# A change to a kernel

A Trainium2 kernel in raw Bass. Each change is traced through the code before it is run; then its result is given, and at the end why.

## The inputs

From the reference program:

~~~python
kernel_name = 'mk_prb_d1_jaxref_r8_7be27f'
_drawn_inputs = setup_inputs
def setup_inputs(seed: int=0):
    np.random.seed(seed)
    _w = jnp.asarray
    def _L0_attn_setup():
        import jax, jax.numpy as jnp
        import numpy as np
        N, L, D_IN, H, HD, D_OUT = (4, 256, 128, 16, 64, 128)
        DIM = H * HD
        key = jax.random.key(seed)
        ks = jax.random.split(key, 5)
        s_in = 1.0 / np.sqrt(D_IN)
        s_d = 1.0 / np.sqrt(DIM)
        return {'data': jax.random.normal(ks[0], (N, L, D_IN), jnp.float32), 'W_qkv': jax.random.uniform(ks[1], (D_IN, 3 * DIM), jnp.float32, -s_in, s_in), 'b_qkv': jax.random.uniform(ks[2], (3 * DIM,), jnp.float32, -s_in, s_in), 'W_out': jax.random.uniform(ks[3], (DIM, D_OUT), jnp.float32, -s_d, s_d), 'b_out': jax.random.uniform(ks[4], (D_OUT,), jnp.float32, -s_d, s_d)}
    _L0_attn_in = _L0_attn_setup()
    def _L0_ffn_setup():
        import jax, jax.numpy as jnp
        import numpy as np
        from jax import lax
        T, B, I, M, O = (32, 64, 128, 128, 128)
        def _xavier(key, shape):
            fan_out, fan_in = shape
            limit = float(np.sqrt(6.0 / (fan_in + fan_out)))
            return jax.random.uniform(key, shape, jnp.float32, -limit, limit)
        key = jax.random.key(seed)
        ks = jax.random.split(key, 9)
        x = jax.random.normal(ks[0], (T, B, I), jnp.float32)
        return {'x': x, 'wf': _xavier(ks[1], (M, I)), 'uf': _xavier(ks[2], (M, M)), 'bf': jnp.zeros((M,), jnp.float32), 'wi': _xavier(ks[3], (M, I)), 'ui': _xavier(ks[4], (M, M)), 'bi': jnp.zeros((M,), jnp.float32), 'wc': _xavier(ks[5], (M, I)), 'uc': _xavier(ks[6], (M, M)), 'bc': jnp.zeros((M,), jnp.float32), 'wo': _xavier(ks[7], (O, I)), 'uo': _xavier(ks[8], (O, M)), 'bo': jnp.zeros((O,), jnp.float32), 'in_c': jnp.zeros((M,), jnp.float32)}
    _L0_ffn_in = _L0_ffn_setup()
    _d = {'L0_attn_data': _L0_attn_in['data'], 'L0_attn_W_qkv': _L0_attn_in['W_qkv'], 'L0_attn_b_qkv': _L0_attn_in['b_qkv'], 'L0_attn_W_out': _L0_attn_in['W_out'], 'L0_attn_b_out': _L0_attn_in['b_out'], 'L0_ffn_wf': _L0_ffn_in['wf'], 'L0_ffn_uf': _L0_ffn_in['uf'], 'L0_ffn_bf': _L0_ffn_in['bf'], 'L0_ffn_wi': _L0_ffn_in['wi'], 'L0_ffn_ui': _L0_ffn_in['ui'], 'L0_ffn_bi': _L0_ffn_in['bi'], 'L0_ffn_wc': _L0_ffn_in['wc'], 'L0_ffn_uc': _L0_ffn_in['uc'], 'L0_ffn_bc': _L0_ffn_in['bc'], 'L0_ffn_wo': _L0_ffn_in['wo'], 'L0_ffn_uo': _L0_ffn_in['uo'], 'L0_ffn_bo': _L0_ffn_in['bo'], 'L0_ffn_in_c': _L0_ffn_in['in_c']}
    _x0 = _d['L0_attn_data']
    _d['L0_attn_data'] = jax.random.normal(jax.random.fold_in(jax.random.key(seed), 1), (8, 512, 128), dtype=_x0.dtype)
    del _x0
    return _d
def setup_inputs(seed=0):
    import zlib
    import numpy as np
    out = dict(_drawn_inputs(seed))
    spreads = {'L0_ffn_bf': (0.0, 0.736),
     'L0_ffn_bi': (0.0, 0.698),
     'L0_ffn_bc': (0.0, 0.1),
     'L0_ffn_bo': (0.0, 0.1),
     'L0_ffn_in_c': (0.0, 0.8)}
    factors = {'L0_attn_W_qkv': 3.775, 'L0_attn_b_out': 3.666}
    for name, (base, spread) in spreads.items():
        noise = np.random.default_rng([zlib.crc32(name.encode()), seed]).standard_normal(out[name].shape)
        drawn = base * np.exp(spread * noise) if base else spread * noise
        out[name] = jnp.asarray(drawn.astype(out[name].dtype))
    for name, factor in factors.items():
        out[name] = (out[name] * factor).astype(out[name].dtype)
    return out
~~~

## The kernel

This version passes the check below. Parts that the changes do not touch are left out, as marked.

~~~python
import concourse.bass as bass
from concourse import mybir
from contextlib import ExitStack
def build_block(nc, data, W_qkv, b_qkv, W_out, b_out, wf, uf, bf, wi, ui, bi, wc, uc, bc, wo, uo, bo, in_c, out):
    f32 = mybir.dt.float32
    f32r = mybir.dt.float32r
    ALU = mybir.AluOpType
    ACT = mybir.ActivationFunctionType
    AX = mybir.AxisListType
    P = 128
    N, L, D = data.shape
    DIM = W_qkv.shape[1] // 3
    PAIRS = DIM // P
    HD = P // 2
    TB = L // P
    SCALE = float(HD) ** -0.5
    EPS = 1e-5
    HALVES = 2
    STRETCHES = PAIRS // 2
    BIASES = 3 * PAIRS + 6
    B_V, B_OUT, B_F, B_I, B_C, B_O, IN_C = 2 * PAIRS, 3 * PAIRS, 25, 26, 27, 28, 29
    OWN = [slice(0, HD), slice(HD, P)]
    AUX = [slice(0, 1), slice(HD, HD + 1)]
    W_PARTS = (2, 0, 1)
# ... lines 25 to 28 left out
    with ctx:
        def sb(name, shape, dt=f32):
            return ctx.enter_context(nc.sbuf_tensor(name, shape, dt))
        def sem(name):
            return ctx.enter_context(nc.semaphore(name))
# ... lines 34 to 39 left out
        XH = sb("XH", [P, N, L], f32r)
        XL = sb("XL", [P, N, L], f32r)
        WH = sb("WH", [P, 3 * DIM], f32r)
        WL = sb("WL", [P, 3 * DIM], f32r)
        WO = sb("WO", [P, PAIRS, D])
        VALL = sb("VALL", [P, TB, DIM])
        XSH = sb("XSH", [P, L], f32r)
        XSL = sb("XSL", [P, L], f32r)
        QH = sb("QH", [P, 4, L], f32r)
        QL = sb("QL", [P, 4, L], f32r)
        KH = sb("KH", [P, 4, L], f32r)
        KL = sb("KL", [P, 4, L], f32r)
        MROW = sb("MROW", [P, 2, L], f32r)
        ONEROW = sb("ONEROW", [P, P], f32r)
        PSUMK = sb("PSUMK", [P, 2, 2, L])
        R16 = sb("R16", [P, L // 32])
        RD = sb("RD", [P, 2, L])
        AT = sb("AT", [P, PAIRS, L])
        OT = sb("OT", [P, L])
        TG = sb("TG", [P, L])
        RES = sb("RES", [P, TB, D])
        gwH = sb("gwH", [P, 8, P], f32r)
        gwL = sb("gwL", [P, 8, P], f32r)
        DH = sb("DH", [P, L], f32r)
        DL = sb("DL", [P, L], f32r)
        NM = sb("NM", [P, HD])
        TM = sb("TM", [4 * TB, P])
# ... lines 67 to 78 left out
        st = ctx.enter_context(nc.psum_tensor("st", [P, 2, 2, L], f32))
        mx = ctx.enter_context(nc.psum_tensor("mx", [P, 2, L], f32))
        pv = ctx.enter_context(nc.psum_tensor("pv", [P, L], f32))
        misc = ctx.enter_context(nc.psum_tensor("misc", [P, L], f32))
# ... lines 83 to 87 left out
        GATES = (0, 2, 1)
# ... lines 89 to 99 left out
        bn_part, bn_done, std_done, rstd_done, xn_done, xt_done, xh_done, xl_done = (
            sem("bn_part"), sem("bn_done"), sem("std_done"), sem("rstd_done"), sem("xn_done"), sem("xt_done"),
            sem("xh_done"), sem("xl_done"))
        wh_done, wl_done = sem("wh_done"), sem("wl_done")
        state_kept, v_half, p_half = sem("state_kept"), sem("v_half"), sem("p_half")
# ... lines 105 to 107 left out
        q_done, k_done, v_done, den_done, o_done, tr_done = (
            sem("q_done"), sem("k_done"), sem("v_done"), sem("den_done"), sem("o_done"), sem("tr_done"))
        st_done, mx_done, pv_done = sem("st_done"), sem("mx_done"), sem("pv_done")
        v_evac, q_hi, k_hi, exp_done, pv_evac, o_evac = (
            sem("v_evac"), sem("q_hi"), sem("k_hi"), sem("exp_done"),
            sem("pv_evac"), sem("o_evac"))
        q_lo, k_lo, red_done, max_turned, tm_done, den_used, r16_done, rd_done, out_done = (
            sem("q_lo"), sem("k_lo"), sem("red_done"), sem("max_turned"), sem("tm_done"), sem("den_used"), sem("r16_done"),
            sem("rd_done"), sem("out_done"))
        sum_part, sum_done, norm_done, last_norm = sem("sum_part"), sem("sum_done"), sem("norm_done"), sem("last_norm")
        d_m = sem("d_m")
        d_xs, d_res, out_rows = sem("d_xs"), sem("d_res"), sem("out_rows")
        def wait(eng, s, value):
            if not (isinstance(value, int) and value <= 0):
                eng.wait_ge(s, value)
        def placed(n, j):
            return (STRETCHES * n + j + 1) * 32
        def batches(eng, step):
            step(0, True, False)
            with eng.Fori(1, N - 1) as n:
                step(n, False, False)
            step(N - 1, False, True)
        block = ctx.enter_context(nc.Block())
        @block.sync
        def _(sp):
# ... lines 133 to 143 left out
            def stage_x(n):
                sp.wait_ge(xl_done, 1 if isinstance(n, int) and n == 0 else N)
                sp.dma_start(XSH[:, :].bitcast(f32), XH[:, n, :].bitcast(f32)).then_inc(d_xs, 16)
                sp.dma_start(XSL[:, :].bitcast(f32), XL[:, n, :].bitcast(f32)).then_inc(d_xs, 16)
            def place_max(n, j):
                sp.wait_ge(tm_done, STRETCHES * n + j + 1)
                sp.sem_inc(passed_sp, 1)
                for h in range(2):
                    sp.dma_start(MROW[AUX[h], :, :].bitcast(f32).rearrange("p a (b j) -> p (a b) j", j=P),
                                 TM[2 * TB * h:2 * TB * h + 2 * TB, :]).then_inc(d_m, 16)
            stage_x(0)
            sp.wait_ge(pads_set, 4)
            place_max(0, 0)
            def step(n, first, last):
                for j in range(STRETCHES):
                    if j == 0 and not first:
                        sp.wait_ge(state_lo, N + 1)
                        sp.dma_start(RES[:, :, :], data_t[:, n - 1, :, :]).then_inc(d_res, 16)
                    if j == 1 and not last:
                        sp.wait_ge(v_done, 8 * n + 8)
                        sp.wait_ge(q_done, 8 * n + 8)
                        sp.wait_ge(k_done, 8 * n + 8)
                        sp.sem_inc(passed_sp, 1)
                        stage_x(n + 1)
                    if not (last and j == 3):
                        place_max(n, j + 1)
                    if j == 1 and not first:
                        sp.wait_ge(out_done, n)
                        sp.sem_inc(passed_sp, 1)
                        sp.dma_start(out_t[:, n - 1, :, :], RES[:, :, :]).then_inc(out_rows, 16)
                    if j == 3 and not first:
                        sp.wait_ge(out_rows, 16 * n)
                        sp.sem_inc(passed_sp, 1)
# ... lines 177 to 182 left out
        def _(pool):
# ... lines 184 to 196 left out
            def lo_weights(order):
                i = W_PARTS[order]
                pool.wait_ge(wh_done, order + 1)
                nc.gpsimd.tensor_tensor(WL[:, i * DIM:(i + 1) * DIM], W_raw[:, i * DIM:(i + 1) * DIM],
                                        WH[:, i * DIM:(i + 1) * DIM], ALU.subtract).then_inc(wl_done, 1)
            for order in range(3):
                lo_weights(order)
            def normalise(t, s):
                pool.wait_ge(rd_done, t + 1)
                pool.wait_ge(pv_evac, t + 1)
                nc.gpsimd.tensor_tensor(AT[:, s % PAIRS, :], AT[:, s % PAIRS, :], RD[:, s % 2, :],
                                        ALU.mult).then_inc(norm_done, 1)
            def first_sum(t, s):
                pool.wait_ge(exp_done, 4 * t + 2)
                wait(pool, den_done, t - 1)
                e = probs[:, s % 2, :, :, :]
                nc.gpsimd.tensor_tensor(PSUMK[:, s % 2, :, :], e[:, :, 0, :], e[:, :, 1, :], ALU.add).then_inc(sum_part, 1)
            def second_sum(t, s):
                pool.wait_ge(exp_done, 4 * t + 3)
                pool.wait_ge(sum_part, 2 * t + 1)
                nc.gpsimd.tensor_tensor(PSUMK[:, s % 2, :, :], PSUMK[:, s % 2, :, :], probs[:, s % 2, :, 2, :],
                                        ALU.add).then_inc(sum_part, 1)
            def third_sum(t, s):
                pool.wait_ge(exp_done, 4 * t + 4)
                pool.wait_ge(sum_part, 2 * t + 2)
                nc.gpsimd.tensor_tensor(PSUMK[:, s % 2, :, :], PSUMK[:, s % 2, :, :], probs[:, s % 2, :, 3, :],
                                        ALU.add).then_inc(sum_done, 1)
            def step(n, first, last):
                for j in range(STRETCHES):
                    s, t = 2 * j, 8 * n + 2 * j
                    if not (first and j == 0):
                        normalise(t - 1, s - 1)
                    for k in range(2):
                        first_sum(t + k, s + k)
                        second_sum(t + k, s + k)
                        third_sum(t + k, s + k)
                    normalise(t, s)
            batches(pool, step)
        @block.scalar
        def _(act):
            act.wait_ge(bias_tr, 1)
            nc.scalar.copy(bcol[:, 0:BIASES], misc[:, 0:BIASES]).then_inc(bias_col, 1)
            def deviation(n0, n1):
                act.wait_ge(bn_done, TB * n1)
                act.wait_ge(eps_set, 1)
                nc.scalar.activation(std[:, n0:n1, :], mv[:, n0:n1, :, 1], ACT.Sqrt, bias=epst[:, :]).then_inc(std_done, 1)
            def hi_x(n):
                act.wait_ge(xt_done, n + 1)
                nc.scalar.copy(XH[:, n, :], x_banks[n]).then_inc(xh_done, 1)
            def hi_weights(order):
                i = W_PARTS[order]
                act.wait_ge(ld_W[i], 16)
                nc.scalar.copy(WH[:, i * DIM:(i + 1) * DIM], W_raw[:, i * DIM:(i + 1) * DIM]).then_inc(wh_done, 1)
            def tanh_gate(s, k):
                g = GATES[k]
                act.wait_ge(gate_done, 3 * s + k + 1)
                nc.scalar.activation(tg if g == 2 else gate_banks[k], gate_banks[k], ACT.Tanh,
                                     bias=bcol[:, B_C:B_C + 1] if g == 2 else bhalf[:, g:g + 1],
                                     scale=1.0 if g == 2 else 0.5).then_inc(t_done, 1)
            def hi_state(step, source=misc[:, :]):
                act.wait_ge(state_done, step + 1)
                nc.scalar.copy(DH[:, :], source).then_inc(state_hi, 1)
            def keep_state(s):
                act.wait_ge(state_done, s + 2)
                nc.scalar.copy(state, misc[:, :]).then_inc(state_kept, 1)
            def tanh_h(n):
                act.wait_ge(h_done, n + 1)
                nc.scalar.activation(OT[:, :], misc[:, :], ACT.Tanh, bias=bcol[:, B_O:B_O + 1]).then_inc(ht_done, 1)
            def hi_q(t, s, source):
                act.wait_ge(q_done, t + 1)
                wait(act, st_done, 4 * t - 12)
                nc.scalar.activation(QH[:, s % 4, :], source, ACT.Identity,
                                     bias=bcol[:, s % PAIRS:s % PAIRS + 1]).then_inc(q_hi, 1)
            def hi_k(t, s, source):
                act.wait_ge(k_done, t + 1)
                wait(act, st_done, 4 * t - 12)
                nc.scalar.activation(KH[:, s % 4, :], source, ACT.Identity,
                                     bias=bcol[:, PAIRS + s % PAIRS:PAIRS + s % PAIRS + 1]).then_inc(k_hi, 1)
            def evac_v(projected, half, tb, source):
                act.wait_ge(v_done, projected)
                nc.scalar.copy(VALL[:, tb, half * L:(half + 1) * L], source).then_inc(v_evac, 1)
            def evac_pv(n, t, s):
                act.wait_ge(pv_done, t + 1)
                if s == 0:
                    wait(act, o_done, n)
                nc.scalar.copy(AT[:, s % PAIRS, :], value_banks[s % 2]).then_inc(pv_evac, 1)
            def exps(t, s, u):
                act.wait_ge(st_done, 4 * t + u + 1)
                if u == 0:
                    wait(act, pv_done, t - 1)
                    wait(act, sum_done, t - 1)
                nc.scalar.activation(probs[:, s % 2, :, u, :], st[:, u % 2, :, :], ACT.Exp,
                                     scale=SCALE).then_inc(exp_done, 1)
            deviation(0, 2)
            hi_weights(0)
# ... lines 292 to 294 left out
            hi_weights(2)
            for tb in range(TB):
                evac_v(tb + 1, 0, tb, first_v[tb])
            deviation(2, N)
            for s in range(3):
                hi_q(s, s, first_q[s])
                hi_k(s, s, first_k[s])
            for n in range(2, N):
                hi_x(n)
                if n >= 6:
                    k = n - 6
                    act.wait_ge(gw_tr, k + 1)
                    nc.scalar.mul(gwH[:, 4 * k:4 * k + 4, :], w_banks[k].rearrange("p (w m) -> p w m", m=P),
                                  0.5 if k else 1.0).then_inc(gw_hi, 1)
            hi_q(3, 3, first_q[3])
            hi_k(3, 3, first_k[3])
# ... lines 311 to 314 left out
            def evac_values(t, j):
                for k in range(2):
                    evac_v(6 + t, 1 if j < 2 else 0, 2 * (j % 2) + k, value_banks[k])
            def recur(s):
                for k in range(3):
                    tanh_gate(s, k)
            def step(n, first, last):
                for j in range(STRETCHES):
                    s, t = 2 * j, 8 * n + 2 * j
                    ahead = not (last and j >= 2)
                    if not (first and j == 0):
                        evac_pv(n, t - 1, s - 1)
                    exps(t, s, 0)
                    exps(t, s, 1)
                    exps(t, s, 2)
                    if first:
                        evac_values(t, j)
                    exps(t, s, 3)
                    if first:
                        recur(s)
                    for u in range(TB):
                        exps(t + 1, s + 1, u)
                    if first:
                        keep_state(s)
                        hi_state(s + 1)
                    if ahead:
                        if not first:
                            evac_values(t, j)
                        for k in range(2):
                            hi_q(t + 4 + k, s + 4 + k, q_banks[k])
                            hi_k(t + 4 + k, s + 4 + k, k_banks[k])
                    if first:
                        recur(s + 1)
                    if j == 0 and not first:
                        tanh_h(n - 1)
                    if last and j == 3:
                        tanh_h(N - 1)
                    if first:
                        keep_state(s + 1)
                        hi_state(s + 2)
# ... lines 355 to 358 left out
        def _(dve):
            nc.vector.memset(epst[:, :], EPS).then_inc(eps_set, 1)
            def moments(m):
                for k in range(2):
                    n = 2 * m + k
                    for b in range(TB):
                        nc.vector.bn_stats(stats[:, n, b, :], x_all[:, n, b, :]).then_inc(bn_part, 1)
                for k in range(2):
                    n = 2 * m + k
                    for b in range(TB):
                        dve.wait_ge(bn_part, TB * n + b + 1)
                        nc.vector.bn_aggr(mv[:, n, b, :], stats[:, n, b, :]).then_inc(bn_done, 1)
            def inverse_deviation(count, n0, n1):
                dve.wait_ge(std_done, count)
                nc.vector.reciprocal(rstd[:, n0:n1, :], std[:, n0:n1, :]).then_inc(rstd_done, 1)
            def standardise(n):
                dve.wait_ge(rstd_done, 1 if n < 2 else 2)
                wait(dve, xt_done, n - 3)
                for b in range(TB):
                    nc.vector.tensor_scalar(xn[n % 4][:, b, :], x_all[:, n, b, :], mv[:, n, b, 0:1], rstd[:, n, b:b + 1],
                                            ALU.subtract, ALU.mult).then_inc(xn_done, 1)
            def lo_x(n):
                dve.wait_ge(xh_done, n + 1)
                nc.vector.tensor_tensor(XL[:, n, :], x_banks[n], XH[:, n, :], ALU.subtract).then_inc(xl_done, 1)
            def lo_state(step, source=misc[:, :]):
                dve.wait_ge(state_hi, step + 1)
                nc.vector.tensor_tensor(DL[:, :], source, DH[:, :], ALU.subtract).then_inc(state_lo, 1)
            def forget(s):
                dve.wait_ge(t_done, 3 * s + 1)
                wait(dve, state_kept, s)
                nc.vector.scalar_tensor_tensor(tf, gate_banks[0], 1.0, state, ALU.add, ALU.mult).then_inc(ab_done, 1)
            def admit(s):
                dve.wait_ge(t_done, 3 * s + 3)
                nc.vector.scalar_tensor_tensor(misc[:, :], misc[:, :], 1.0, tg, ALU.add, ALU.mult).then_inc(ab_done, 1)
            def update(s):
                dve.wait_ge(ab_done, 2 * s + 2)
                nc.vector.scalar_tensor_tensor(misc[:, :], tf, 0.5, misc[:, :], ALU.mult, ALU.add).then_inc(state_done, 1)
            def lo_k(t, s, source):
                dve.wait_ge(k_hi, t + 1)
                nc.vector.scalar_tensor_tensor(KL[:, s % 4, :], source,
                                               bcol[:, PAIRS + s % PAIRS:PAIRS + s % PAIRS + 1],
                                               KH[:, s % 4, :], ALU.add, ALU.subtract).then_inc(k_lo, 1)
            def lo_q(t, s, source):
                dve.wait_ge(q_hi, t + 1)
                nc.vector.scalar_tensor_tensor(QL[:, s % 4, :], source, bcol[:, s % PAIRS:s % PAIRS + 1],
                                               QH[:, s % 4, :], ALU.add, ALU.subtract).then_inc(q_lo, 1)
            def maxima(t, s, b, turned=0):
                wait(dve, max_turned, turned)
                dve.wait_ge(mx_done, 4 * t + b + 1)
                nc.vector.tensor_reduce(NM[:, 0:4 * TB].rearrange("p (h a b) -> p h a b", h=2, a=2)[:, :, s % 2, b],
                                        mx[:, :, :], AX.X, ALU.max, negate=True).then_inc(red_done, 1)
            def take_max(count):
                dve.wait_ge(max_turned, count + 1)
                wait(dve, d_m, 32 * count)
                nc.vector.tensor_copy(TM[:, :], mx[0:4 * TB, 0, 0:P]).then_inc(tm_done, 1)
            def divisors(t, s, source):
                r = RD[:, s % 2, :]
                dve.wait_ge(den_done, t + 1)
                wait(dve, norm_done, t - 1)
                nc.vector.transpose(r, source).then_inc(den_used, 1)
                dve.wait_ge(den_used, t + 1)
                nc.vector.reciprocal(R16[:, :], r.rearrange("p (c j) -> p c j", j=32)[:, :, 0]).then_inc(r16_done, 1)
                dve.wait_ge(r16_done, t + 1)
                nc.vector.transpose(r.rearrange("p (c j) -> p c j", j=32),
                                    R16[:, :].unsqueeze(2).to_broadcast([P, L // 32, 32])).then_inc(rd_done, 1)
            def join(n, last=False):
                dve.wait_ge(o_done, n + 1)
                dve.wait_ge(ht_done, n + 1)
                nc.vector.scalar_tensor_tensor(OT[:, :], (mx[:, 0, :] if last else mx[:, 1, :]), bfin[:, :], OT[:, :], ALU.add,
                                               ALU.add).then_inc(o_evac, 1)
            def finish(n):
                dve.wait_ge(tr_done, n + 1)
                dve.wait_ge(d_res, 16 * n + 16)
                nc.vector.tensor_tensor(RES[:, :, :], misc[:, :].rearrange("p (b d) -> p b d", d=D), RES[:, :, :],
                                        ALU.add).then_inc(out_done, 1)
            def lo_gates(k):
                dve.wait_ge(gw_hi, k + 1)
                nc.vector.scalar_tensor_tensor(gwL[:, 4 * k:4 * k + 4, :],
                                               w_banks[k].rearrange("p (w m) -> p w m", m=P), 0.5 if k else 1.0,
                                               gwH[:, 4 * k:4 * k + 4, :], ALU.mult, ALU.subtract).then_inc(gw_lo, 1)
            dve.wait_ge(ld_x0, 16)
# ... lines 440 to 478 left out
            lo_state(0, state)
            def step(n, first, last):
                for j in range(STRETCHES):
                    s, t = 2 * j, 8 * n + 2 * j
                    ahead = not (last and j >= 2)
                    coming = not (last and j == 3)
                    if coming:
                        maxima(t + 2, s + 2, 0, STRETCHES * n + j + 1)
                        for b in range(1, TB):
                            maxima(t + 2, s + 2, b)
                    if first:
                        forget(s)
                        admit(s)
                        update(s)
                    if coming:
                        for b in range(TB - 1):
                            maxima(t + 3, s + 3, b)
                    if first:
                        lo_state(s + 1)
                    if coming:
                        maxima(t + 3, s + 3, 3)
                    if ahead:
                        for k in range(2):
                            lo_q(t + 4 + k, s + 4 + k, q_banks[k])
                            lo_k(t + 4 + k, s + 4 + k, k_banks[k])
                    if first:
                        forget(s + 1)
                        admit(s + 1)
                    if j == 0 and not first:
                        join(n - 1)
                    if j == 1 and not first:
                        finish(n - 1)
                    if coming:
                        take_max(STRETCHES * n + j + 1)
                    if first:
                        update(s + 1)
                        lo_state(s + 2)
                    divisors(t, s, mx[:, 1, :])
                    divisors(t + 1, s + 1, mx[:, 0, :] if coming else st[:, 0, 0, :])
            batches(dve, step)
            dve.wait_ge(pv_done, 8 * N)
            dve.wait_ge(rd_done, 8 * N)
            nc.vector.tensor_tensor(AT[:, PAIRS - 1, :], misc[:, :], RD[:, 1, :], ALU.mult).then_inc(last_norm, 1)
            join(N - 1, True)
            finish(N - 1)
        @block.tensor
        def _(pe):
            def product(dst, terms):
                for i, (stationary, moving) in enumerate(terms):
                    last = nc.tensor.matmul(dst, stationary, moving, start=(i == 0), stop=(i == len(terms) - 1))
                return last
            pe.wait_ge(id1, 1)
            pe.wait_ge(ld_b, 16 * 7)
            nc.tensor.transpose(misc[:, 0:BIASES], brow[0:BIASES, :], ident[0:BIASES, 0:BIASES]).then_inc(bias_tr, 1)
            def turn_x(n):
                pe.wait_ge(xn_done, TB * n + TB)
                if n == 2:
                    pe.wait_ge(v_evac, TB)
                if n == 4:
                    pe.wait_ge(q_lo, 1)
                if n == 5:
                    pe.wait_ge(k_lo, 1)
                if n >= 6:
                    pe.wait_ge(xl_done, n - 3)
                for b in range(TB):
                    last = nc.tensor.transpose(x_banks[n][:, b * P:(b + 1) * P], xn[n % 4][:, b, :], ident[:, :])
                last.then_inc(xt_done, 1)
            def recurrence(g, n, done, at, dst=misc):
                for i, (stationary, moving) in enumerate([(gwH[:, g, :], XH[:, n, :]), (gwL[:, g, :], XH[:, n, :]),
                                                          (gwH[:, g, :], XL[:, n, :]), (gwH[:, 4 + g, :], DH[:, :]),
                                                          (gwL[:, 4 + g, :], DH[:, :]), (gwH[:, 4 + g, :], DL[:, :])]):
                    if i == 3:
                        pe.wait_ge(state_hi, at + 1)
                        pe.wait_ge(state_lo, at + 1)
                    last = nc.tensor.matmul(dst[:, :], stationary, moving, start=(i == 0), stop=(i == 5))
                last.then_inc(done, 1)
            def project(n, s, column, done, dst):
                nn = n + s // PAIRS
                c = slice(column + (s % PAIRS) * P, column + (s % PAIRS) * P + P)
                product(dst[:, :], [(WH[:, c], XH[:, nn, :]), (WL[:, c], XH[:, nn, :]),
                                     (WH[:, c], XL[:, nn, :])]).then_inc(done, 1)
            def pair_of_halves(groups, swap, done):
                for i in range(3):
                    for h in range(2):
                        dst, terms = groups[h ^ swap]
                        stationary, moving = terms[i]
                        last = nc.tensor.matmul(dst, stationary[OWN[h], :], moving[OWN[h], :], start=(swap == 0 and i == 0),
                                                stop=(swap == 1 and i == 2))
                        if i == 2:
                            last.then_inc(done[h ^ swap], 1)
            def project_pair(s, k, swap):
                groups = []
                for column, dst in ((0, q_banks[k]), (DIM, k_banks[k])):
                    c = slice(column + (s % PAIRS) * P, column + (s % PAIRS) * P + P)
                    groups.append((dst, [(WH[:, c], XSH), (WL[:, c], XSH), (WH[:, c], XSL)]))
                pair_of_halves(groups, swap, (q_done, k_done) if swap else (p_half, p_half))
            def project_values(half, tb, swap, n, j):
                if swap:
                    pe.wait_ge(v_half, 8 * n + 2 * j + 2)
                elif j == 2:
                    pe.wait_ge(d_xs, 32 * n + 64)
                c = slice(2 * DIM + half * L, 2 * DIM + (half + 1) * L)
                groups = []
                for k in range(2):
                    b = slice((tb + k) * P, (tb + k + 1) * P)
                    groups.append((value_banks[k], [(XSH[:, b], WH[:, c]), (XSL[:, b], WH[:, c]), (XSH[:, b], WL[:, c])]))
                pair_of_halves(groups, swap, (v_done, v_done) if swap else (v_half, v_half))
            def project_v(half, tb, hi=XSH, lo=XSL, dst=misc):
                c = slice(2 * DIM + half * L, 2 * DIM + (half + 1) * L)
                b = slice(tb * P, (tb + 1) * P)
                product(dst[:, :], [(hi[:, b], WH[:, c]), (lo[:, b], WH[:, c]),
                                    (hi[:, b], WL[:, c])]).then_inc(v_done, 1)
            def score_maxima(t, s, b):
                if b == 0:
                    pe.wait_ge(q_hi, t + 1)
                    pe.wait_ge(k_hi, t + 1)
                wait(pe, red_done, 4 * t + b)
                for h in range(2):
                    last = nc.tensor.matmul(mx[:, h, :], QH[OWN[h], s % 4, b * P:(b + 1) * P], KH[OWN[h], s % 4, :],
                                            start=True, stop=True)
                last.then_inc(mx_done, 1)
            def turn_max(t):
                pe.wait_ge(red_done, 4 * t + 8)
                nc.tensor.matmul(mx[0:HD, 0, 0:P], NM[:, :], ident[:, :], start=True, stop=True).then_inc(max_turned, 1)
            def scores(n, t, s, u, parts=range(4)):
                b = slice(u * P, (u + 1) * P)
                terms = ((KH, QH), (KH, QL), (KL, QH))
                if 0 in parts:
                    wait(pe, exp_done, 4 * t + u - 1)
                for i in parts:
                    if i < 3:
                        k, q = terms[i]
                        for h in range(2):
                            nc.tensor.matmul(st[:, u % 2, h, :], k[OWN[h], s % 4, b], q[OWN[h], s % 4, :],
                                             start=(i == 0), stop=False)
                    else:
                        if u == 0 and s % 2 == 0:
                            pe.wait_ge(d_m, placed(n, s // 2))
                        for h in range(2):
                            last = nc.tensor.matmul(st[:, u % 2, h, :], ONEROW[OWN[h], :], MROW[OWN[h], s % 2, :],
                                                    start=False, stop=True)
                        last.then_inc(st_done, 1)
            def values(n, t, s, blocks=range(TB)):
                for kb in blocks:
                    for h in range(2):
                        last = nc.tensor.matmul(value_banks[s % 2][OWN[h], :],
                                                VALL[:, kb, s * P + h * HD:s * P + (h + 1) * HD],
                                                probs[:, s % 2, h, kb, :], start=(kb == 0), stop=(kb == TB - 1))
                    if kb == TB - 1:
                        last.then_inc(pv_done, 1)
            def sums(t, s, dst):
                pe.wait_ge(sum_done, t + 1)
                for h in range(2):
                    last = nc.tensor.matmul(dst[OWN[h], :], ones[:, :], PSUMK[:, s % 2, h, :], start=True, stop=True)
                last.then_inc(den_done, 1)
            def project_out(dst, pairs=range(PAIRS)):
                for c in pairs:
                    last = nc.tensor.matmul(dst, WO[:, c, :], AT[:, c, :], start=(c == 0), stop=(c == PAIRS - 1))
                if c == PAIRS - 1:
                    last.then_inc(o_done, 1)
            def turn_out(n):
                pe.wait_ge(o_evac, n + 1)
                for b in range(TB):
                    last = nc.tensor.transpose(misc[:, b * P:(b + 1) * P], OT[:, b * P:(b + 1) * P], ident[:, :])
                last.then_inc(tr_done, 1)
            def turn_gates(k):
                pe.wait_ge(ld_w, 16 * 8)
                for i in range(4):
                    last = nc.tensor.transpose(w_banks[k][:, i * P:(i + 1) * P], w_raw[:, 4 * k + i, :], ident[:, :])
                last.then_inc(gw_tr, 1)
            turn_x(0)
            turn_x(1)
            pe.wait_ge(xl_done, 1)
            pe.wait_ge(wl_done, 1)
            for tb in range(TB):
                project_v(0, tb, XH[:, 0, :], XL[:, 0, :], first_v[tb])
            pe.wait_ge(bias_col, 1)
            for s in range(3):
                wait(pe, v_evac, 2 * s)
                if s == 2:
                    pe.wait_ge(xl_done, 2)
                pe.wait_ge(wl_done, 2)
                project(0, s, 0, q_done, first_q[s])
                pe.wait_ge(wl_done, 3)
                project(0, s, DIM, k_done, first_k[s])
            for n in range(2, 6):
                turn_x(n)
                if n == 4:
                    pe.wait_ge(ld_wo, 16)
                    pe.wait_ge(q_lo, 2)
                    for c in range(PAIRS):
                        last = nc.tensor.matmul(st[:, 0, 0, 0:1], WO[:, c, :], bcol[:, B_V + c:B_V + c + 1],
                                                start=(c == 0), stop=(c == PAIRS - 1))
                    last.then_inc(bias_fold, 1)
            pe.wait_ge(q_lo, 3)
            pe.wait_ge(k_lo, 3)
            for m in range(4):
                score_maxima(0, 0, m)
                if m < 2:
                    turn_x(6 + m)
                if m == 1:
                    turn_gates(0)
                    pe.wait_ge(bias_fin, 1)
                    turn_gates(1)
            pe.wait_ge(xl_done, 6)
            project(0, 3, 0, q_done, first_q[3])
            project(0, 3, DIM, k_done, first_k[3])
            for m in range(4):
                score_maxima(1, 1, m)
            pe.wait_ge(pads_nm, 1)
            turn_max(0)
            pe.wait_ge(ones_set, 1)
            pe.wait_ge(pads_set, 4)
            pe.wait_ge(d_xs, 32)
            pe.wait_ge(xl_done, N)
            pe.wait_ge(gw_lo, 2)
            def gates(s, evacuated):
                recurrence(0, s, gate_done, s, gate_banks[0])
                pe.wait_ge(red_done, evacuated)
                recurrence(2, s, gate_done, s, gate_banks[1])
                recurrence(1, s, gate_done, s, gate_banks[2])
            def step(n, first, last):
                for j in range(STRETCHES):
                    s, t = 2 * j, 8 * n + 2 * j
                    ahead = not (last and j >= 2)
                    coming = not (last and j == 3)
                    if coming:
                        pe.wait_ge(tm_done, STRETCHES * n + j + 1)
                        wait(pe, den_used, t)
                        score_maxima(t + 2, s + 2, 0)
                        pe.wait_ge(q_lo, t + 4)
                        pe.wait_ge(k_lo, t + 4)
                    scores(n, t, s, 0)
                    if first:
                        scores(n, t, s, 1, (0, 1, 2))
                        score_maxima(t + 2, s + 2, 1)
                        scores(n, t, s, 1, (3,))
                        wait(pe, pv_evac, t)
                        project_values(1 if j < 2 else 0, 2 * (j % 2), 0, n, j)
                        scores(n, t, s, 2, (0, 1))
                        score_maxima(t + 2, s + 2, 2)
                        scores(n, t, s, 2, (2, 3))
                        project_values(1 if j < 2 else 0, 2 * (j % 2), 1, n, j)
                        scores(n, t, s, 3, (0, 1))
                        score_maxima(t + 2, s + 2, 3)
                        scores(n, t, s, 3, (2, 3))
                        pe.wait_ge(v_evac, 6 + t)
                        gates(s, 4 * (t + 3))
                        scores(n, t + 1, s + 1, 0)
                        pe.wait_ge(t_done, 3 * s + 2)
                        score_maxima(t + 3, s + 3, 0)
                        scores(n, t + 1, s + 1, 1)
                        scores(n, t + 1, s + 1, 2)
                        scores(n, t + 1, s + 1, 3, (0, 1))
                        score_maxima(t + 3, s + 3, 1)
                        scores(n, t + 1, s + 1, 3, (2, 3))
                    else:
                        scores(n, t, s, 1)
                        if coming:
                            score_maxima(t + 2, s + 2, 1)
                        if ahead:
                            wait(pe, pv_evac, t)
                            project_values(1 if j < 2 else 0, 2 * (j % 2), 0, n, j)
                        scores(n, t, s, 2)
                        if coming:
                            score_maxima(t + 2, s + 2, 2)
                        scores(n, t, s, 3)
                        scores(n, t + 1, s + 1, 0, (0, 1))
                        if coming:
                            score_maxima(t + 2, s + 2, 3)
                        scores(n, t + 1, s + 1, 0, (2, 3))
                        scores(n, t + 1, s + 1, 1)
                        if coming:
                            score_maxima(t + 3, s + 3, 0)
                        scores(n, t + 1, s + 1, 2)
                        scores(n, t + 1, s + 1, 3, (0, 1, 2))
                        if coming:
                            score_maxima(t + 3, s + 3, 1)
                        scores(n, t + 1, s + 1, 3, (3,))
                        if ahead:
                            project_values(1 if j < 2 else 0, 2 * (j % 2), 1, n, j)
                    if ahead:
                        pe.wait_ge(exp_done, 4 * t + 7)
                        project_pair(s + 4, 0, 0)
                    if coming:
                        score_maxima(t + 3, s + 3, 2)
                    if ahead:
                        pe.wait_ge(exp_done, 4 * t + 8)
                        project_pair(s + 5, 1, 0)
                        pe.wait_ge(p_half, 4 * (STRETCHES * n + j) + 2)
                        project_pair(s + 4, 0, 1)
                        pe.wait_ge(p_half, 4 * (STRETCHES * n + j) + 4)
                        project_pair(s + 5, 1, 1)
                    if coming:
                        score_maxima(t + 3, s + 3, 3)
                    if first:
                        pe.wait_ge(ab_done, 2 * s + 2)
                        pe.wait_ge(state_kept, s + 1)
                        gates(s + 1, 4 * (t + 4))
                    if j == 0 and not first:
                        pe.wait_ge(v_evac, 6 + t)
                        recurrence(3, n - 1, h_done, N)
                        pe.wait_ge(red_done, 4 * (t + 4))
                        pe.wait_ge(norm_done, 8 * n)
                        project_out(mx[:, 1, :])
                    if j == 1 and not first:
                        pe.wait_ge(v_evac, 6 + t)
                        turn_out(n - 1)
                    if last and j == 3:
                        pe.wait_ge(pv_evac, t)
                        recurrence(3, N - 1, h_done, N)
                        pe.wait_ge(norm_done, 8 * N - 2)
                        project_out(mx[:, 0, :], range(PAIRS - 2))
                    if first:
                        pe.wait_ge(ab_done, 2 * s + 3)
                    elif ahead:
                        pe.wait_ge(v_evac, 6 + t)
                    else:
                        pe.wait_ge(pv_evac, t)
                    pe.wait_ge(exp_done, 4 * t + 4)
                    pe.wait_ge(v_evac, 8 * n + (4 if j < 2 else 8))
                    values(n, t, s, (0, 1))
                    if coming:
                        turn_max(t + 2)
                    values(n, t, s, (2, 3))
                    if first:
                        pe.wait_ge(t_done, 3 * s + 5)
                    elif j == 0:
                        pe.wait_ge(o_evac, n)
                    if coming:
                        pe.wait_ge(red_done, 4 * (t + 4))
                    sums(t, s, mx[:, 1, :])
                    if first:
                        pe.wait_ge(state_lo, s + 3)
                        pe.wait_ge(state_kept, s + 2)
                    elif j == 0:
                        pe.wait_ge(ht_done, n)
                    elif j == 1:
                        pe.wait_ge(out_done, n)
                    elif last and j == 3:
                        pe.wait_ge(ht_done, N)
                    pe.wait_ge(exp_done, 4 * t + 8)
                    if coming:
                        values(n, t + 1, s + 1, (0, 1))
                        pe.wait_ge(tm_done, STRETCHES * n + j + 2)
                        sums(t + 1, s + 1, mx[:, 0, :])
                        values(n, t + 1, s + 1, (2, 3))
                    else:
                        sums(t + 1, s + 1, st[:, 0, 0, :])
                        values(n, t + 1, s + 1)
# ... lines 829 to 834 left out
_INS = ['L0_attn_data', 'L0_attn_W_qkv', 'L0_attn_b_qkv', 'L0_attn_W_out', 'L0_attn_b_out', 'L0_ffn_wf', 'L0_ffn_uf',
        'L0_ffn_bf', 'L0_ffn_wi', 'L0_ffn_ui', 'L0_ffn_bi', 'L0_ffn_wc', 'L0_ffn_uc', 'L0_ffn_bc', 'L0_ffn_wo',
        'L0_ffn_uo', 'L0_ffn_bo', 'L0_ffn_in_c']
def kernel(**inputs):
# ... lines 839 to 844 left out
    for name in _INS:
        a = _np.ascontiguousarray(inputs[name])
        arrays[f"in_{name}_dram"] = a
        args.append(nc.dram_tensor(f"in_{name}_dram", a.shape, _mybir.dt.from_np(a.dtype), kind="ExternalInput").ap())
    shape = arrays["in_L0_attn_data_dram"].shape
    args.append(nc.dram_tensor("out_dram", shape, _mybir.dt.float32, kind="ExternalOutput").ap())
# ... lines 851 to 854 left out
~~~

## The check

Each version is built for the chip and then run in the instruction-level simulator with its race detector on. The run must end, and the outputs must be finite and agree with the reference within bounds. A version can fail by a data race, a semaphore race, a deadlock, NaN or inf, wrong values, a read of memory that it has not written, or a refusal by the build. The simulator fills memory that was never written with NaN and refuses most reads of bytes that still belong to an earlier tile.

## Change 1, to the kernel above

~~~diff
--- before.py
+++ after.py
@@ -557,32 +557,42 @@
                 c = slice(column + (s % PAIRS) * P, column + (s % PAIRS) * P + P)
                 product(dst[:, :], [(WH[:, c], XH[:, nn, :]), (WL[:, c], XH[:, nn, :]),
                                      (WH[:, c], XL[:, nn, :])]).then_inc(done, 1)
-            def pair_of_halves(groups, swap, done):
-                for i in range(3):
+            def pair_of_halves(groups, slots, halved, done):
+                for slot in slots:
+                    swap, i = slot // 3, slot % 3
                     for h in range(2):
                         dst, terms = groups[h ^ swap]
                         stationary, moving = terms[i]
-                        last = nc.tensor.matmul(dst, stationary[OWN[h], :], moving[OWN[h], :], start=(swap == 0 and i == 0),
-                                                stop=(swap == 1 and i == 2))
-                        if i == 2:
+                        last = nc.tensor.matmul(dst, stationary[OWN[h], :], moving[OWN[h], :], start=(slot == 0),
+                                                stop=(slot == 5))
+                        if slot == 2:
+                            last.then_inc(halved, 1)
+                        if slot == 5:
                             last.then_inc(done[h ^ swap], 1)
-            def project_pair(s, k, swap):
+            def project_pair(s, k, t, slots):
                 groups = []
                 for column, dst in ((0, q_banks[k]), (DIM, k_banks[k])):
                     c = slice(column + (s % PAIRS) * P, column + (s % PAIRS) * P + P)
                     groups.append((dst, [(WH[:, c], XSH), (WL[:, c], XSH), (WH[:, c], XSL)]))
-                pair_of_halves(groups, swap, (q_done, k_done) if swap else (p_half, p_half))
-            def project_values(half, tb, swap, n, j):
-                if swap:
-                    pe.wait_ge(v_half, 8 * n + 2 * j + 2)
-                elif j == 2:
-                    pe.wait_ge(d_xs, 32 * n + 64)
+                if 0 in slots:
+                    pe.wait_ge(exp_done, 4 * t + 7 + k)
+                if 3 in slots:
+                    pe.wait_ge(p_half, 2 * t + 2 + 2 * k)
+                pair_of_halves(groups, slots, p_half, (q_done, k_done))
+            def project_values(t, j, slots, staged):
+                half, tb = 1 if j < 2 else 0, 2 * (j % 2)
                 c = slice(2 * DIM + half * L, 2 * DIM + (half + 1) * L)
                 groups = []
                 for k in range(2):
                     b = slice((tb + k) * P, (tb + k + 1) * P)
                     groups.append((value_banks[k], [(XSH[:, b], WH[:, c]), (XSL[:, b], WH[:, c]), (XSH[:, b], WL[:, c])]))
-                pair_of_halves(groups, swap, (v_done, v_done) if swap else (v_half, v_half))
+                if 0 in slots:
+                    wait(pe, pv_evac, t)
+                    if j == 2:
+                        pe.wait_ge(d_xs, staged)
+                if 3 in slots:
+                    pe.wait_ge(v_half, t + 2)
+                pair_of_halves(groups, slots, v_half, (v_done, v_done))
             def project_v(half, tb, hi=XSH, lo=XSL, dst=misc):
                 c = slice(2 * DIM + half * L, 2 * DIM + (half + 1) * L)
                 b = slice(tb * P, (tb + 1) * P)
@@ -713,12 +723,11 @@
                         scores(n, t, s, 1, (0, 1, 2))
                         score_maxima(t + 2, s + 2, 1)
                         scores(n, t, s, 1, (3,))
-                        wait(pe, pv_evac, t)
-                        project_values(1 if j < 2 else 0, 2 * (j % 2), 0, n, j)
+                        project_values(t, j, (0, 1, 2), 0)
                         scores(n, t, s, 2, (0, 1))
                         score_maxima(t + 2, s + 2, 2)
                         scores(n, t, s, 2, (2, 3))
-                        project_values(1 if j < 2 else 0, 2 * (j % 2), 1, n, j)
+                        project_values(t, j, (3, 4, 5), 0)
                         scores(n, t, s, 3, (0, 1))
                         score_maxima(t + 2, s + 2, 3)
                         scores(n, t, s, 3, (2, 3))
@@ -733,42 +742,45 @@
                         score_maxima(t + 3, s + 3, 1)
                         scores(n, t + 1, s + 1, 3, (2, 3))
                     else:
+                        staged = 32 * n + 64
                         scores(n, t, s, 1)
                         if coming:
                             score_maxima(t + 2, s + 2, 1)
                         if ahead:
-                            wait(pe, pv_evac, t)
-                            project_values(1 if j < 2 else 0, 2 * (j % 2), 0, n, j)
+                            project_values(t, j, (0,), staged)
                         scores(n, t, s, 2)
+                        scores(n, t, s, 3, (0, 1))
                         if coming:
                             score_maxima(t + 2, s + 2, 2)
-                        scores(n, t, s, 3)
-                        scores(n, t + 1, s + 1, 0, (0, 1))
+                        if ahead:
+                            project_values(t, j, (1,), staged)
+                        scores(n, t, s, 3, (2, 3))
+                        scores(n, t + 1, s + 1, 0)
                         if coming:
                             score_maxima(t + 2, s + 2, 3)
-                        scores(n, t + 1, s + 1, 0, (2, 3))
+                        if ahead:
+                            project_values(t, j, (2,), staged)
                         scores(n, t + 1, s + 1, 1)
+                        scores(n, t + 1, s + 1, 2, (0, 1))
                         if coming:
                             score_maxima(t + 3, s + 3, 0)
-                        scores(n, t + 1, s + 1, 2)
-                        scores(n, t + 1, s + 1, 3, (0, 1, 2))
+                        scores(n, t + 1, s + 1, 2, (2, 3))
+                        if ahead:
+                            project_values(t, j, (3,), staged)
+                        scores(n, t + 1, s + 1, 3)
                         if coming:
                             score_maxima(t + 3, s + 3, 1)
-                        scores(n, t + 1, s + 1, 3, (3,))
-                        if ahead:
-                            project_values(1 if j < 2 else 0, 2 * (j % 2), 1, n, j)
                     if ahead:
-                        pe.wait_ge(exp_done, 4 * t + 7)
-                        project_pair(s + 4, 0, 0)
+                        project_pair(s + 4, 0, t, (0, 1, 2))
+                        if not first:
+                            project_values(t, j, (4, 5), 0)
+                        project_pair(s + 5, 1, t, (0, 1))
                     if coming:
                         score_maxima(t + 3, s + 3, 2)
                     if ahead:
-                        pe.wait_ge(exp_done, 4 * t + 8)
-                        project_pair(s + 5, 1, 0)
-                        pe.wait_ge(p_half, 4 * (STRETCHES * n + j) + 2)
-                        project_pair(s + 4, 0, 1)
-                        pe.wait_ge(p_half, 4 * (STRETCHES * n + j) + 4)
-                        project_pair(s + 5, 1, 1)
+                        project_pair(s + 5, 1, t, (2,))
+                        project_pair(s + 4, 0, t, (3, 4, 5))
+                        project_pair(s + 5, 1, t, (3, 4, 5))
                     if coming:
                         score_maxima(t + 3, s + 3, 3)
                     if first:
~~~

### Trace

1. The hunks in diff order.
 - `pair_of_halves` takes `slots` 0 to 5, with `swap, i = slot // 3, slot % 3`. It increments `halved` at slot 2 and `done` at slot 5.
 - `project_pair` takes `t` and `slots`; the waits on `exp_done` and `p_half` move inside. Banks `q_banks[k]`, `k_banks[k]`.
 - `project_values` takes `t, j, slots, staged`; the waits on `pv_evac`, `d_xs` and `v_half` move inside. Banks `value_banks`.
 - First-batch branch: two calls, (0,1,2) and (3,4,5), each with `staged` 0.
 - Other batches: `staged = 32 * n + 64`; value slots are spread singly, and the splits of `scores` and `score_maxima` move.
 - Tail: value slots (4,5) go after `project_pair(s + 4, 0, ...)`, and the pair for k=1 is split around `score_maxima(t + 3, s + 3, 2)`.

2. Slot arithmetic. Slots 0,1,2 write group h with rows `OWN[h]`; slots 3,4,5 write group h^1. `start=(slot == 0)` equals the old `swap == 0 and i == 0`, and `stop=(slot == 5)` equals the old stop. Each h gets one start, on its own bank. At slot 3 h=0 writes group 1 and increments `done[1]` at slot 5, as before. The arithmetic is identical.

3. Do the half counts still match? `p_half` rises by 2 per pair call set, so 4 per stretch. With t = 8n+2j, the old 4*(4n+j)+2 is 2t+2, and the new threshold 2t+2+2k gives 2t+2 and 2t+4. For n=0, j=0: 2 and 4. For n=3, j=1 (t=26): 54 and 56, after 13 stretches of 4 = 52. `v_half`: old 8n+2j+2 = t+2, two increments per stretch, so t=0 waits for 2 and t=26 for 28. All match, and the k=1 slot 2 is issued before either p_half wait. The row-tile handover in a bank is still guarded by these waits, which the Trainium skill's PSUM page needs because different row tiles may not write one bank at the same time.

4. Can the swapped k=0 pair meet trouble with k=1 half finished? Order is pair0 (0,1,2), values (4,5), pair1 (0,1), maxima, pair1 (2), pair0 (3,4,5), pair1 (3,4,5). The banks of pair0, pair1, values and `mx` are different tensors or indices as far as the printed uses show (the definition of the bank names is left out). No later `start` falls on an open group within the sequence. Nothing wrong here.

5. Are the moved exp waits able to deadlock? `exp_done` ≥ 4t+8 for k=1 now stands before `score_maxima(t + 3, s + 3, 2)`. ScalarE runs all eight `exps` of the stretch before `evac_values` when not first; they need `st_done` up to 4t+8, already issued. In the first batch ScalarE passes `recur(s)`, needing `gate_done`, also issued earlier by `gates(s, ...)`. After the exps it waits `v_done` ≥ 6+t, supplied by value slots (4,5) that depend on nothing later. No cycle.

6. Score order when not first. `scores(n, t, s, 3, (0, 1))` waits `exp_done` ≥ 4t+2, served by exps u=1, whose `st_done` ≥ 4t+2 is met by scores u=1. Maxima (t+2, 2) waits `red_done` ≥ 4(t+2)+2, served by DVE after b=1. `scores(t+1, 2, (0,1))` waits 4(t+1)+1, meaning exps (t+1, 0), whose scores were fully issued. Parts (2,3) finish each group before its bank is reused. The last batch, j=3, runs with `coming` and `ahead` false and only scores; that is consistent too.

7. Value banks held open longer, from slot 0 to slot 5: does anything else use pv or misc between? `recurrence(3, ...)`, `turn_out` and `values` come after slot 5 and after `v_evac` ≥ 6+t for ahead stretches. Slot 0 waits `pv_evac` ≥ t. Closed.

8. The `d_xs` wait, non-first batches. At j=2, slot 0 waits 32n+64: n=1 gives 96, i.e. three stagings (32 each) done, the third being `stage_x(2)`. For n=6: 256, eight stagings. Same as before.

9. The `d_xs` wait, first batch. The old code, with swap 0 and j=2, did `pe.wait_ge(d_xs, 32 * n + 64)`, which at n=0 is 64. The new call is `project_values(t, j, (0, 1, 2), 0)`, so at j=2 it does `pe.wait_ge(d_xs, 0)`, which holds nothing back. Who writes XSH and XSL then? SP at n=0, j=1 waits `v_done` 8, `q_done` 8, `k_done` 8 and issues `stage_x(1)`, taking `d_xs` from 32 to 64. PE at n=0, j=2 (t=4) reads `XSH[:, b]` and `XSL[:, b]` in slots 0 to 2, then again in 3 to 5 and in `project_pair(s + 4, ...)`.

10. Does another wait order them? PE's earlier `pe.wait_ge(d_xs, 32)` covers only `stage_x(0)`. Before the j=2 slots PE also passes `tm_done` ≥ 3, `q_lo`/`k_lo` ≥ 8, and inside scores u=0 `d_m` ≥ placed(0,2) = 96. `d_m` 96 comes from `place_max(0, 2)`, which SP issues after `stage_x(1)`. That proves the staging DMAs were issued, not that all their data landed: the Trainium skill's DMA page says completion is not FIFO per issuing engine, and that only the full 16 means all data landed. Each copy of `place_max` moves 8 source rows, so it uses at most 8 engines, while each staging copy of 128 partitions uses 16; its completion cannot cover the others. `tm_done` comes through `d_m` ≥ 64 and DVE work, with no `d_xs`. No printed ScalarE, VectorE or Pool line waits on `d_xs`; the left-out set-up precedes this staging.

11. Consequence. The DMA writes to XSH/XSL for sample 1 and PE's reads at n=0, j=2 are unordered. In time the copies may well have landed, since gates and several matmuls lie between, so numbers might even be right; a happens-before detector still sees the pair. Whether the builder objects to a wait for 0 cannot be told from the printed code.

12. Ranking. Slot counts, half waits, bank lifetimes and queue cycles hold. The one loss is the 64 threshold of `d_xs` in the first batch at j=2, leaving the reads of XSH and XSL against two in-flight DMAs unordered. The expected first failure is a data race there. The residual doubt is a detector that treats later DMAs on the SP queue as proof of the earlier ones.

Verdict before the run: it fails with a data race (chance of passing: 12 in 100).

### Result

The version failed with a data race.

~~~text
RaceCondition: Single-core race (core 0)
READ(XSH) without proper synchronization with prior op WRITE(XSH) that updates d_xs to 48, but this READ only waited on d_xs >= 32. The prior op is SDMA packets on HWDGE queue of SP (qSPDynamicHW) engines 0,1,2,3,4,5,6,7,8,9,10,11,12,13,14,15 (#29 on engine 0).
Prior Instruction I-92 :  SP DMACopy wait:S[xl_done]>=8 out=[dt.float32@XSH_set:[[512, 128], [1, 512]]] in=[dt.float32@XH_set+512:[[4096, 128], [1, 512]]] queue=qSPDynamicHW mode=Copy oob_is_err=True cce_op=AluOpType.bypass single_packet=False ant_dge_precooked=False  update:S[d_xs]+=16
Current Instruction I-2940 :  PE Matmult out=[dt.float32@misc_set:[[512, 128], [1, 512]]] in=[dt.float32r@WH_set+198656:[[3072, 64], [1, 512]], dt.float32r@XSH_set+32896:[[512, 64], [1, 128]]] start_tensor_calc=True stop_tensor_calc=False tile_size=(64, 128) tile_position=(64, 0) 
~~~

## Trying a fix

Step 9 found it. `XH_set+512` is sample 1, whose XSH copy takes `d_xs` to 48; the READ, slot 0 at j=2 with `WH_set+198656`, waited only 32. The first-batch call must supply 64. The other literal zeros accompany slots without 0, so they are unused.

~~~diff
--- before.py
+++ after.py
@@ -724,5 +724,5 @@
                         score_maxima(t + 2, s + 2, 1)
                         scores(n, t, s, 1, (3,))
-                        project_values(t, j, (0, 1, 2), 0)
+                        project_values(t, j, (0, 1, 2), 32 * n + 64)
                         scores(n, t, s, 2, (0, 1))
                         score_maxima(t + 2, s + 2, 2)
~~~

At n=0 and j=2 the wait becomes 64, the full count of both copies of `stage_x(0)` and both of `stage_x(1)`, before slot 0 reads XSH or XSL. Later slots and pairs follow on the same queue. SP needs only `v_done`, `q_done` and `k_done` of 8, all from stretches 0 and 1, so no cycle appears. The remaining risk is a second fault in the spread slots, hidden so far; their counts agree with the old ones. Chance of passing: 93 in 100.

The patched version passed the check.

The run confirms the cure: the full wait of 64 is back, and the rest of the change stays (not run on a chip). It gives up nothing the earlier version had. "SP needs only" is false: `stage_x(1)` also waits on `xl_done` for N, and `place_max(0, 1)` before it on `tm_done`. "All from stretches 0 and 1" is false too: four of each 8 precede stretch 0. Still no cycle.

## Why change 1 failed

The Trainium skill's DMA page gives the deciding rule: a copy's semaphore shows that all its data has landed only once it has reached the full count. Before the change, `32 * n + 64`, computed inside `project_values`, supplied that count at every call with `swap` 0 and `j == 2`, the first batch included. `stage_x(2)` cannot have been issued by then, so the full count means that both new copies have landed. A chip could read stale samples too (not run).

The trace in hindsight. The forecast before the run was right. Step 9 decided it, by setting the old threshold of 64 against the new 0. Step 10 closed the detour through `d_m` 96 and `tm_done` 3, and its counts recompute: `placed(0, 2)` is 3 * 32, and `place_max(0, 2)` is issued after `stage_x(1)`. The message settles two doubts: the build accepted the wait for 0 (step 11), and the detector did not take later DMAs of the SP queue as proof for this READ (step 12). Step 1 is wrong that the waits on `d_xs` and `v_half` move inside `project_values`: both stood there before the change, and only the one on `pv_evac` moves in. Steps 4, 7 and 10 leaned on left-out lines, the bank definitions and the set-up; the patched version passed with the slots spread as the change has them. Step 11's remark that the copies "may well have landed" is a guess that no run tested.

To carry over. When a wait's threshold moves from a formula inside a helper to an argument, evaluate the old formula at every call, the peeled first batch included. A later DMA's semaphore on the same queue does not stand in for the lost wait when that DMA does not use every engine that moves the bytes read.
